# A change to a kernel

A Trainium2 kernel in Tile for eight cores. Each change is traced through the code before it is run; then its result is given, and at the end why.

## The reference

~~~python
import numpy as np
import jax
import jax.numpy as jnp
def _softmax(x, axis=-1):
    return jax.nn.softmax(x, axis=axis)
def _gelu(x):
    return jax.nn.gelu(x, approximate=True)
def _silu(x):
    return jax.nn.silu(x)
def _sigmoid(x):
    return jax.nn.sigmoid(x)
def _layernorm(x, axis=-1, eps=1e-5):
    m = jnp.mean(x, axis=axis, keepdims=True)
    v = jnp.var(x, axis=axis, keepdims=True)
    return (x - m) / jnp.sqrt(v + eps)
def _scatter_add(tgt, idx, src, axis=0):
    return tgt.at[idx].add(src)
def _segment_sum(src, seg, n):
    return jax.ops.segment_sum(src, seg, n)
kernel_name = 'mk_rec_standalone_d1_rec_724ae1'
def setup_float32(seed: int = 0):
    np.random.seed(seed)
    _w = jnp.asarray
    def _rec_inputs():
        import jax
        import jax.numpy as jnp
        _rk = jax.random.key(0)
        r_feature_emb = 7.22013e-05 + 1.00017 * jax.random.normal(jax.random.fold_in(_rk, 1), (4096, 32, 64), jnp.float32)
        return r_feature_emb
    r_feature_emb = _rec_inputs()
    def _L0_rec_setup():
        import jax, jax.numpy as jnp
        import numpy as np
        from itertools import combinations
        NUM_FIELDS = 32
        EMBED = 64
        PAIRS = np.array(list(combinations(range(NUM_FIELDS), 2)), dtype=np.int32)
        key = jax.random.key(0)
        k1, k2 = jax.random.split(key)
        feature_emb = jax.random.normal(k1, (4096, NUM_FIELDS, EMBED), dtype=jnp.float32)
        W = jax.random.normal(k2, (PAIRS.shape[0], EMBED, EMBED), dtype=jnp.float32) * (1.0 / np.sqrt(EMBED))
        return {'feature_emb': feature_emb, 'W': W}
    _L0_rec_all = _L0_rec_setup()
    _L0_rec_in = {k: v for k, v in _L0_rec_all.items() if k in ('W', )}
    del _L0_rec_all
    return {
        "r_feature_emb": r_feature_emb,
        "L0_rec_W": _L0_rec_in["W"],
    }
def reference_float32(r_feature_emb, L0_rec_W):
    import jax
    import jax.numpy as jnp
    def _L0_rec_ref(feature_emb, W):
        import jax, jax.numpy as jnp
        import numpy as np
        from itertools import combinations
        NUM_FIELDS = 32
        EMBED = 64
        PAIRS = np.array(list(combinations(range(NUM_FIELDS), 2)), dtype=np.int32)
        idx_i = jnp.asarray(PAIRS[:, 0])
        idx_j = jnp.asarray(PAIRS[:, 1])
        v_i = feature_emb[:, idx_i, :]
        v_j = feature_emb[:, idx_j, :]
        proj = jnp.einsum('bpe,pfe->bpf', v_i, W)
        return proj * v_j
    y = _L0_rec_ref(r_feature_emb, L0_rec_W)
    return y
_drawn_inputs = setup_float32
def setup_float32(seed=0):
    import zlib
    import numpy as np
    out = dict(_drawn_inputs(seed))
    spreads = {}
    factors = {}
    for name, (base, spread) in spreads.items():
        noise = np.random.default_rng([zlib.crc32(name.encode()), seed]).standard_normal(out[name].shape)
        drawn = base * np.exp(spread * noise) if base else spread * noise
        out[name] = jnp.asarray(drawn.astype(out[name].dtype))
    for name, factor in factors.items():
        out[name] = (out[name] * factor).astype(out[name].dtype)
    return out
def setup_inputs():
    return {k: jnp.asarray(v).astype(jnp.bfloat16) for k, v in setup_float32(0).items()}
def reference(**inputs):
    out = reference_float32(**{k: v.astype(jnp.float32) for k, v in inputs.items()})
    return jax.tree.map(lambda v: v.astype(jnp.bfloat16), out)
~~~

## The kernel

This version passes the check below.

~~~python
from concourse import mybir
from concourse.libnrt import PhysicalAddress, get_dma_mask_from_physical, logical_to_physical_core_id
from concourse.masks import make_identity
NF = 32
E = 64
NP = 496
CP = 32
NT = 4
NB = 4
GROUPS = [list(range(8))]
BF = mybir.dt.bfloat16
F32 = mybir.dt.float32
OFF = [i * (NF - 1) - i * (i - 1) // 2 for i in range(NF)]
def input_shard_spec():
    return {"r_feature_emb": (("core_a", "core_b", "hbm"), None, None)}
def segments(p0, p1):
    out = []
    for i in range(NF - 1):
        lo, hi = max(p0, OFF[i]), min(p1, OFF[i] + NF - 1 - i)
        if lo < hi:
            out.append((i, lo, hi, i + 1 + lo - OFF[i]))
    return out
def chip_cores(arm):
    me = arm.logical % 8
    return me, [logical_to_physical_core_id(arm.logical - me + r, arm.node_id_4) for r in range(8)]
def kernel(tc, ins, outs):
    nc = tc.nc
    x = ins["r_feature_emb"].rearrange("(t b) f e -> t b (f e)", b=128)
    w = ins["L0_rec_W"].rearrange("p f e -> (p f) e")
    out = outs[0].rearrange("(k t b) p f -> k t b (p f)", b=128, t=NT)
    pid = nc.partition_id()
    root = pid == 0
    POOL = mybir.EngineType.Pool
    chunks = [(p, min(p + CP, NP)) for p in range(0, NP, CP)]
    with (
        tc.sbuf_pool(name="const", bufs=1) as const,
        tc.sbuf_pool(name="wn", bufs=2) as wn_pool,
        tc.sbuf_pool(name="wt", bufs=2) as wt_pool,
        tc.sbuf_pool(name="stage", bufs=4) as st_pool,
        tc.sbuf_pool(name="slots", bufs=1) as sl_pool,
        tc.psum_pool(name="pt", bufs=2) as pt_pool,
        tc.psum_pool(name="pm", bufs=3) as pm_pool,
    ):
        ident = const.tile([128, 128], BF, name="ident")
        make_identity(nc, ident[:])
        xs = [const.tile([128, NF * E], BF, name=f"x{t}") for t in range(NT)]
        xts = [const.tile([E, NF, 128], BF, name=f"xt{t}") for t in range(NT)]
        slots = [[sl_pool.tile([128, CP * E], BF, name=f"slot{b}_{p}") for p in range(8)] for b in range(NB)]
        def load_w(c):
            p0, p1 = chunks[c]
            rows = (p1 - p0) * E
            n = rows // 128
            wn = wn_pool.tile([128, CP // 2, E], BF, name="wn")
            nc.scalar.dma_start(out=wn[:, :n, :], in_=w[p0 * E : p1 * E, :].rearrange("(q s) e -> q s e", q=128))
            wt = wt_pool.tile([E, CP * E], BF, name="wt")
            wv = wt[:, :rows].rearrange("e (q s) -> e q s", q=128)
            for g in range(0, n, 8):
                m = min(8, n - g)
                ps = pt_pool.tile([E, 8, 128], BF, name="ps")
                for s in range(m):
                    nc.tensor.transpose(ps[:, s, :], wn[:, g + s, :], ident[:])
                nc.vector.tensor_copy(wv[:, :, g : g + m], ps[:, :m, :].rearrange("e s q -> e q s"))
            return wt
        def load_x(t):
            nc.sync.dma_start(out=xs[t][:], in_=x[t])
            for g in range(0, NF, 8):
                ps = pt_pool.tile([E, 8, 128], BF, name="ps")
                for s in range(8):
                    nc.tensor.transpose(ps[:, s, :], xs[t][:, (g + s) * E : (g + s + 1) * E], ident[:])
                nc.scalar.copy(xts[t][:, g : g + 8, :], ps[:])
        rnd = 0
        for c, (p0, p1) in enumerate(chunks):
            wt = load_w(c)
            cols = (p1 - p0) * E
            for t in range(NT):
                if c == 0:
                    load_x(t)
                st = st_pool.tile([128, CP * E], BF, name="st")
                for h in range(p0, p1, 16):
                    pm = pm_pool.tile([128, 1024], F32, name="pm")
                    for b in range(h, h + 16, 8):
                        for i, lo, hi, j in segments(b, b + 8):
                            nc.tensor.matmul(
                                pm[:, (lo - h) * E : (hi - h) * E],
                                xts[t][:, i, :],
                                wt[:, (lo - p0) * E : (hi - p0) * E],
                                start=True,
                                stop=True,
                            )
                    for i, lo, hi, j in segments(h, h + 16):
                        nc.vector.tensor_mul(
                            st[:, (lo - p0) * E : (hi - p0) * E],
                            pm[:, (lo - h) * E : (hi - h) * E],
                            xs[t][:, j * E : (j + hi - lo) * E],
                        )
                sl = slots[rnd % NB]
                with tc.collective(replica_groups=GROUPS, shared_outs=[s[:] for s in sl[1:]], sems=2, alternate_barrier_sems=True, stream=rnd % NB) as cc:
                    for arm in tc.SwitchCoreId([POOL], n=128):
                        me, phys = chip_cores(arm)
                        if me:
                            to = PhysicalAddress.from_phys(phys[0], node_id=arm.node_id_4)
                            cc.remote_dma(
                                sl[me][:, :cols],
                                st[:, :cols],
                                remote_sem=cc.sems[me // 4],
                                pid=to.pnc,
                                routing_id=to.rid,
                                dma_engine_mask=get_dma_mask_from_physical(arm.pa.phys, phys[0]),
                            )
                        else:
                            cc.wait_entry_barrier(synchronizes=[])
                            for g in (range(1, 4), range(4, 8)):
                                n = sum(get_dma_mask_from_physical(phys[p], phys[0]).bit_count() for p in g)
                                cc.wait_inc(cc.sems[g[0] // 4], n, acquire=[sl[p][:] for p in g])
                nc.scalar.dma_start(out=out[0, t][:, p0 * E : p1 * E], in_=st[:, :cols], cond=root)
                for p in range(1, 8):
                    nc.sync.dma_start(out=out[p, t][:, p0 * E : p1 * E], in_=sl[p][:, :cols], cond=root)
                rnd += 1
~~~

## The check

Each version is built for the chip and then run in the instruction-level simulator with its race detector on. The run must end, and the outputs must be finite and agree with the reference within bounds. A version can fail by a data race, a semaphore race, a deadlock, NaN or inf, wrong values, a read of memory that it has not written, or a refusal by the build. The simulator fills memory that was never written with NaN and refuses most reads of bytes that still belong to an earlier tile. Tile gives a tile its slot at its first write; tiles of one tag take their slots in the order in which the code first writes them, while other ready work may be reordered; a deadlock over slots is found when the kernel is built. The race detector takes semaphore waits and drains, with what follows from them, as order. Queue order serves between TensorE's matmuls and transposes, except in the row-tile case below; on another engine it does not order a compute instruction's write after an earlier compute instruction's read, whatever the distance. It also counts as data races, when nothing orders them, two engines on one PSUM bank and 32-partition quadrant, reads included; two matmuls from different row tiles of one tiling mode into one bank and quadrant; and two Pool instructions in which different Q7 cores both read or both write the same 16 partitions, the cores being counted from each operand's start partition. A wait on an engine's compute instruction covers its earlier compute instructions. Most reads of SBUF or PSUM bytes last written under another tensor's name are refused, padding included.

## Change 1, to the kernel above

~~~diff
--- before.py
+++ after.py
@@ -5,11 +5,14 @@
 E = 64
 NP = 496
 CP = 32
+SUB = 8
 NT = 4
 NB = 4
+LAG = 2
 GROUPS = [list(range(8))]
 BF = mybir.dt.bfloat16
 F32 = mybir.dt.float32
+ENG = mybir.EngineType
 OFF = [i * (NF - 1) - i * (i - 1) // 2 for i in range(NF)]
 def input_shard_spec():
     return {"r_feature_emb": (("core_a", "core_b", "hbm"), None, None)}
@@ -28,91 +31,155 @@
     x = ins["r_feature_emb"].rearrange("(t b) f e -> t b (f e)", b=128)
     w = ins["L0_rec_W"].rearrange("p f e -> (p f) e")
     out = outs[0].rearrange("(k t b) p f -> k t b (p f)", b=128, t=NT)
-    pid = nc.partition_id()
-    root = pid == 0
-    POOL = mybir.EngineType.Pool
     chunks = [(p, min(p + CP, NP)) for p in range(0, NP, CP)]
     with (
         tc.sbuf_pool(name="const", bufs=1) as const,
-        tc.sbuf_pool(name="wn", bufs=2) as wn_pool,
         tc.sbuf_pool(name="wt", bufs=2) as wt_pool,
-        tc.sbuf_pool(name="stage", bufs=4) as st_pool,
+        tc.sbuf_pool(name="stage", bufs=5) as st_pool,
         tc.sbuf_pool(name="slots", bufs=1) as sl_pool,
         tc.psum_pool(name="pt", bufs=2) as pt_pool,
         tc.psum_pool(name="pm", bufs=3) as pm_pool,
+        tc.manual_schedule(engines={ENG.SP, ENG.PE, ENG.Activation, ENG.DVE}),
     ):
         ident = const.tile([128, 128], BF, name="ident")
         make_identity(nc, ident[:])
         xs = [const.tile([128, NF * E], BF, name=f"x{t}") for t in range(NT)]
         xts = [const.tile([E, NF, 128], BF, name=f"xt{t}") for t in range(NT)]
-        slots = [[sl_pool.tile([128, CP * E], BF, name=f"slot{b}_{p}") for p in range(8)] for b in range(NB)]
-        def load_w(c):
+        slots = [[None] + [sl_pool.tile([128, CP * E], BF, name=f"slot{b}_{p}") for p in range(1, 8)] for b in range(NB)]
+        wns = {}
+        wn_ring = [const.tile([128, CP // SUB, 4, E], BF, name=f"wn{b}") for b in range(3)]
+        def load_w(c, engine, **kw):
             p0, p1 = chunks[c]
-            rows = (p1 - p0) * E
-            n = rows // 128
-            wn = wn_pool.tile([128, CP // 2, E], BF, name="wn")
-            nc.scalar.dma_start(out=wn[:, :n, :], in_=w[p0 * E : p1 * E, :].rearrange("(q s) e -> q s e", q=128))
-            wt = wt_pool.tile([E, CP * E], BF, name="wt")
-            wv = wt[:, :rows].rearrange("e (q s) -> e q s", q=128)
-            for g in range(0, n, 8):
-                m = min(8, n - g)
+            n = (p1 - p0) // SUB
+            wn = wns[c] = wn_ring[c % 3]
+            src = w[p0 * E : p1 * E, :].rearrange("(u q s) e -> q u (s e)", q=128, s=4)
+            step = 1 if c == 0 else n
+            for u in range(0, n, step):
+                engine.dma_start(
+                    out=wn[:, u : u + step].rearrange("q u s e -> q u (s e)"), in_=src[:, u : u + step], **kw
+                )
+        nc.sync.dma_start(out=xs[0][:, : 16 * E], in_=x[0][:, : 16 * E])
+        load_w(0, nc.scalar)
+        nc.sync.dma_start(out=xs[0][:, 16 * E :], in_=x[0][:, 16 * E :])
+        for t in range(1, NT):
+            nc.sync.dma_start(out=xs[t][:], in_=x[t])
+        pid = nc.partition_id()
+        root = pid == 0
+        peer = pid != 0
+        def flip_w(c, wt, u, copy):
+            ps = pt_pool.tile([E, 8, 128], BF, name="ps")
+            for s in range(4):
+                nc.tensor.transpose(ps[:, s, :], wns[c][:, u, s, :], ident[:])
+            copy(
+                wt[:, u * 512 : (u + 1) * 512].rearrange("e (q s) -> e q s", s=4),
+                ps[:, :4, :].rearrange("e s q -> e q s"),
+            )
+        done = set()
+        def flip_x(c, t):
+            new = [i for i, *_ in segments(*chunks[c]) if (t, i) not in done]
+            done.update((t, i) for i in new)
+            for g in range(0, len(new), 8):
+                part = new[g : g + 8]
                 ps = pt_pool.tile([E, 8, 128], BF, name="ps")
-                for s in range(m):
-                    nc.tensor.transpose(ps[:, s, :], wn[:, g + s, :], ident[:])
-                nc.vector.tensor_copy(wv[:, :, g : g + m], ps[:, :m, :].rearrange("e s q -> e q s"))
-            return wt
-        def load_x(t):
-            nc.sync.dma_start(out=xs[t][:], in_=x[t])
-            for g in range(0, NF, 8):
-                ps = pt_pool.tile([E, 8, 128], BF, name="ps")
-                for s in range(8):
-                    nc.tensor.transpose(ps[:, s, :], xs[t][:, (g + s) * E : (g + s + 1) * E], ident[:])
-                nc.scalar.copy(xts[t][:, g : g + 8, :], ps[:])
-        rnd = 0
-        for c, (p0, p1) in enumerate(chunks):
-            wt = load_w(c)
+                for k, i in enumerate(part):
+                    nc.tensor.transpose(ps[:, k, :], xs[t][:, i * E : (i + 1) * E], ident[:])
+                nc.scalar.copy(xts[t][:, part[0] : part[0] + len(part), :], ps[:, : len(part), :])
+        def project(c, t, wt, pm, h, b):
+            p0, p1 = chunks[c]
+            for i, lo, hi, j in segments(b, b + SUB):
+                nc.tensor.matmul(
+                    pm[:, (lo - h) * E : (hi - h) * E],
+                    xts[t][:, i, :],
+                    wt[:, (lo - p0) * E : (hi - p0) * E],
+                    start=True,
+                    stop=True,
+                )
+        def scale(c, t, st, pm, h, a, b):
+            p0, p1 = chunks[c]
+            for i, lo, hi, j in segments(a, b):
+                nc.vector.tensor_mul(
+                    st[:, (lo - p0) * E : (hi - p0) * E],
+                    pm[:, (lo - h) * E : (hi - h) * E],
+                    xs[t][:, j * E : (j + hi - lo) * E],
+                )
+        def store(k, c, t, src, a, b):
+            p0, p1 = chunks[c]
+            nc.sync.dma_start(
+                out=out[k, t][:, a * E : b * E], in_=src[:, (a - p0) * E : (b - p0) * E], cond=root
+            )
+        def exchange(rnd, c, t, st):
+            p0, p1 = chunks[c]
             cols = (p1 - p0) * E
-            for t in range(NT):
-                if c == 0:
-                    load_x(t)
-                st = st_pool.tile([128, CP * E], BF, name="st")
-                for h in range(p0, p1, 16):
-                    pm = pm_pool.tile([128, 1024], F32, name="pm")
-                    for b in range(h, h + 16, 8):
-                        for i, lo, hi, j in segments(b, b + 8):
-                            nc.tensor.matmul(
-                                pm[:, (lo - h) * E : (hi - h) * E],
-                                xts[t][:, i, :],
-                                wt[:, (lo - p0) * E : (hi - p0) * E],
-                                start=True,
-                                stop=True,
+            sl = slots[rnd % NB]
+            lender = c % 7 + 1 if t == 1 and c + 1 < len(chunks) else None
+            lent = [wns[c + 1][:]] if lender else []
+            with tc.collective(
+                replica_groups=GROUPS,
+                shared_outs=[s[:] for s in sl[1:]] + lent,
+                sems=2,
+                alternate_barrier_sems=True,
+                stream=rnd % NB,
+            ) as cc:
+                for arm in tc.SwitchCoreId([ENG.Pool], n=128):
+                    me, phys = chip_cores(arm)
+                    if me:
+                        to = PhysicalAddress.from_phys(phys[0], node_id=arm.node_id_4)
+                        how = dict(
+                            remote_sem=cc.sems[me // 4],
+                            pid=to.pnc,
+                            routing_id=to.rid,
+                            dma_engine_mask=get_dma_mask_from_physical(arm.pa.phys, phys[0]),
+                        )
+                        if me == lender:
+                            cc.remote_dma(lent[0], lent[0], **how)
+                        cc.remote_dma(sl[me][:, :cols], st[:, :cols], **how)
+                    else:
+                        cc.wait_entry_barrier(synchronizes=[])
+                        for g in (range(1, 4), range(4, 8)):
+                            n = sum(
+                                get_dma_mask_from_physical(phys[p], phys[0]).bit_count() * (2 if p == lender else 1)
+                                for p in g
                             )
-                    for i, lo, hi, j in segments(h, h + 16):
-                        nc.vector.tensor_mul(
-                            st[:, (lo - p0) * E : (hi - p0) * E],
-                            pm[:, (lo - h) * E : (hi - h) * E],
-                            xs[t][:, j * E : (j + hi - lo) * E],
-                        )
-                sl = slots[rnd % NB]
-                with tc.collective(replica_groups=GROUPS, shared_outs=[s[:] for s in sl[1:]], sems=2, alternate_barrier_sems=True, stream=rnd % NB) as cc:
-                    for arm in tc.SwitchCoreId([POOL], n=128):
-                        me, phys = chip_cores(arm)
-                        if me:
-                            to = PhysicalAddress.from_phys(phys[0], node_id=arm.node_id_4)
-                            cc.remote_dma(
-                                sl[me][:, :cols],
-                                st[:, :cols],
-                                remote_sem=cc.sems[me // 4],
-                                pid=to.pnc,
-                                routing_id=to.rid,
-                                dma_engine_mask=get_dma_mask_from_physical(arm.pa.phys, phys[0]),
-                            )
-                        else:
-                            cc.wait_entry_barrier(synchronizes=[])
-                            for g in (range(1, 4), range(4, 8)):
-                                n = sum(get_dma_mask_from_physical(phys[p], phys[0]).bit_count() for p in g)
-                                cc.wait_inc(cc.sems[g[0] // 4], n, acquire=[sl[p][:] for p in g])
-                nc.scalar.dma_start(out=out[0, t][:, p0 * E : p1 * E], in_=st[:, :cols], cond=root)
-                for p in range(1, 8):
-                    nc.sync.dma_start(out=out[p, t][:, p0 * E : p1 * E], in_=sl[p][:, :cols], cond=root)
-                rnd += 1
+                            got = [sl[p][:] for p in g] + (lent if lender in g else [])
+                            cc.wait_inc(cc.sems[g[0] // 4], n, acquire=got)
+        def drain(rnd, c, t):
+            for p in range(1, 8):
+                store(p, c, t, slots[rnd % NB][p], *chunks[c])
+        rounds = [(c, t) for c in range(len(chunks)) for t in range(NT)]
+        wt = None
+        for rnd, (c, t) in enumerate(rounds):
+            p0, p1 = chunks[c]
+            n = (p1 - p0) // SUB
+            if t == 0:
+                wt = wt_pool.tile([E, CP * E], BF, name="wt")
+                if c:
+                    for u in range(n):
+                        flip_w(c, wt, u, nc.scalar.copy)
+            if t == 0 and c + 1 < len(chunks):
+                load_w(c + 1, nc.gpsimd, cond=peer)
+            flip_x(c, t)
+            st = st_pool.tile([128, CP * E], BF, name="st")
+            first = rnd == 0
+            if first:
+                flip_w(c, wt, 0, nc.vector.tensor_copy)
+            for h in range(p0, p1, 2 * SUB):
+                pm = pm_pool.tile([128, 2 * SUB * E], F32, name="pm")
+                for b in (h, h + SUB):
+                    if first and b + SUB < p1:
+                        flip_w(c, wt, (b + SUB - p0) // SUB, nc.scalar.copy)
+                    project(c, t, wt, pm, h, b)
+                    if first:
+                        scale(c, t, st, pm, h, b, b + SUB)
+                        if h == p0:
+                            store(0, c, t, st, b, b + SUB)
+                if not first:
+                    scale(c, t, st, pm, h, h, h + 2 * SUB)
+                if c == 0 and (rnd or h > p0):
+                    store(0, c, t, st, h, h + 2 * SUB)
+            if c:
+                store(0, c, t, st, p0, p1)
+            exchange(rnd, c, t, st)
+            if rnd >= LAG:
+                drain(rnd - LAG, *rounds[rnd - LAG])
+        for k in range(len(rounds) - LAG, len(rounds)):
+            drain(k, *rounds[k])
~~~

### Trace

1. Hunks in order.
 - Constants: `SUB = 8`, `LAG = 2`, `ENG`.
 - Pools: `wn` pool dropped, `stage` 4 to 5, `tc.manual_schedule` on SP, PE, Activation, DVE.
 - Tiles: slot 0 of each bank dropped; `wn_ring` of three const tiles [128, 4, 4, 64].
 - `load_w`: new row layout, engine and `cond` as arguments; x loads moved up front; `peer = pid != 0`.
 - `flip_w`, `flip_x`: transposes on tag `ps`, copies on ScalarE or VectorE.
 - `project`, `scale`, `store`: split from the old loop; all stores on SP.
 - `exchange`: `lent` tile in `shared_outs`, a second `remote_dma` from the lender, doubled count.
 - Main loop: drains two rounds late, tail drains.

2. Weight layout. Rows are split `(u q s)` with q=128, s=4, so row r = 512u + 4q + s. A full chunk has 2048 rows, u = 0..3; the last has 16 pairs, 1024 rows, u = 0..1. The transpose of `wns[c][:, u, s, :]` puts [64, 128] into `ps[:, s, :]`, and the copy goes to `wt[:, u*512:(u+1)*512]` viewed as `e q s`, column 512u + 4q + s. That equals the row number, so `wt` holds W[p, f, e] at column (p, f), as `project` uses it. Each transpose writes 128 bf16 at unit step, an aligned even run, which the Trainium skill's PSUM page says lands in place.

3. Which xts columns exist before use? `flip_x(c, t)` transposes fields not yet in `done`. Chunk 0 (pairs 0..31) has i = 0, 1, since OFF[1] = 31. Chunk 1 (32..63) has i = 1, 2, with OFF[2] = 61, so new = [2]. Chunk 15 (480..495) has i = 25..30; 25 starts at 475 and was done in chunk 14. Fields increase and done ones are a prefix, so each `part` is contiguous and `part[0] + len(part)` is right. `segments` of each block of 8 is a subset of the chunk's fields. Every field is flipped before its first matmul.

4. Round 0. `flip_w(0,...,0)` precedes the loop; b = 0, 8, 16 flip u = 1, 2, 3, each before the project that reads it at b = 8, 16, 24. `scale(b, b+8)` reads the bank just written: 8 pairs × 64 × 4 bytes = 2 KiB. The next project writes the other bank. Stores cover 0..8, 8..16, then 16..32 through `rnd or h > p0`. Rounds 1..3 store 16 at a time and c > 0 whole chunks. No output column of core 0 is missed.

5. PSUM: `ps` is 8×128×2 = 2 KiB, two slots; `pm` 4 KiB, three slots; 2 + 6 = 8 banks, as before. Does any matmul cross a bank? `segments(b, b+8)` bounds each to 512 columns within one bank. Segments sharing a bank all use `start=True` on disjoint columns; no segment is accumulated after another clears bits, so the data stand. ScalarE and VectorE reads against TensorE writes within one tile are ordered by Tile's tracking.

6. SBUF falls: four slot tiles of 4 KiB go and the `wn` pool's 4 KiB goes, against 6 KiB of ring and one 4 KiB stage. No space question.

7. Who writes `wn` on core 0? Chunk 0 is loaded by every core. For c+1 ≥ 1, `load_w(c + 1, nc.gpsimd, cond=peer)` is skipped on core 0. At t == 1 of chunk c the lender, `c % 7 + 1`, sends `cc.remote_dma(lent[0], lent[0], **how)` into core 0's same tile. `flip_w(c+1)` comes at round 4(c+1), after round 4c+1. Core 0's `wait_inc` acquires `lent`, and the collective lists it in `shared_outs`, so the later transposes depend on it. Chunk 1: lender 1, sent in round 1, read in round 4. Chunk 15: c = 14, lender 1, round 57, read in round 60.

8. Does the lender send unwritten bytes? For chunk 15 only u = 0, 1 are loaded, but `lent[0]` is all four. Ring index 15 % 3 = 0 was fully loaded for chunk 12 on every peer, under the same tensor name. Stale halves travel, but `n = 2` at chunk 15 leaves them unread. Ring entries 1 and 2 are first loaded by full chunks.

9. Counts. Can core 0 pass its wait before both DMAs land? The group containing the lender counts its mask bits twice, on `cc.sems[me // 4]`; both DMAs use the same `how`, hence the same semaphore and mask. Group 1..3 goes to semaphore 0, group 4..7 to semaphore 1, agreeing with `me // 4`. Waiting for the exact total leaves no partial sum that satisfies it.

10. Overwrite of `wn` on core 0: the write for chunk c+1 hits ring (c+1) % 3, last read by chunk c-2's transposes in round 4(c-2). Because `lent` is in `shared_outs`, the entry barrier for it covers core 0's earlier accesses just as it does slots. On a peer, the GpSimd load of chunk c+1 overwrites chunk c-2, whose send was in round 4(c-3)+1; that source read is traced on a named tile and the load conflicts with it.

11. Deadlock? Exchange r uses slots r % 4, freed by drain(r-4), issued on SP in round r-2, before exchange r. Stage tile r reuses r-5, whose send needs core 0's drain of round r-9, issued long before. SP in round r waits on collective r-2, already issued. TensorE at round 4c waits for round 4c-3, whose stage tile its own earlier matmuls feed. On core 0, Pool's waits concern rounds whose sends depend only on earlier work. The tail drains 62 and 63 follow the last exchange. No cycle.

12. Operand legality: ScalarE copies PSUM to bf16 SBUF, and no GpSimd operand is in PSUM. A conditional DMA on the GpSimd queue and a comparison `pid != 0` are new; the Trainium skill does not say how the builder takes them, and the printed lines show the equality form on two other queues.

13. Weighing: layout, counts, slot distances and initial writes all close. The riskiest new access is the lender's write into core 0's `wn` ring, closed by `shared_outs=[s[:] for s in sl[1:]] + lent` with `acquire=got`. What remains is builder behaviour around a tile that is both source and shared output, and the conditional load. The forecast is a pass.

Verdict before the run: it passes the check (chance of passing: 73 in 100).

### Result

The version passed the check.

## Why change 1 passed

A near version read memory that it had not written, or went out of bounds:

~~~text
concourse.bass_interp.WorkerFailure: Worker process crashed during simulation: 2 (exit code 1)
Worker 2 raised RuntimeError: Attempt to read data for sbuf tensor wn_11243 (id: 129) accessed memory that's potentially conflicting with
- wn_8854 (line 54, id: 111)
~~~

From that version to this one:

~~~diff
--- before.py
+++ after.py
@@ -35,5 +35,4 @@
     with (
         tc.sbuf_pool(name="const", bufs=1) as const,
-        tc.sbuf_pool(name="wn", bufs=3) as wn_pool,
         tc.sbuf_pool(name="wt", bufs=2) as wt_pool,
         tc.sbuf_pool(name="stage", bufs=5) as st_pool,
@@ -49,8 +48,9 @@
         slots = [[None] + [sl_pool.tile([128, CP * E], BF, name=f"slot{b}_{p}") for p in range(1, 8)] for b in range(NB)]
         wns = {}
+        wn_ring = [const.tile([128, CP // SUB, 4, E], BF, name=f"wn{b}") for b in range(3)]
         def load_w(c, engine, **kw):
             p0, p1 = chunks[c]
             n = (p1 - p0) // SUB
-            wn = wns[c] = wn_pool.tile([128, CP // SUB, 4, E], BF, name="wn")
+            wn = wns[c] = wn_ring[c % 3]
             src = w[p0 * E : p1 * E, :].rearrange("(u q s) e -> q u (s e)", q=128, s=4)
             step = 1 if c == 0 else n
~~~

The weak point is the last W chunk. Chunk 15 covers pairs 480 to 495, so `n = (p1 - p0) // SUB` is 2 and `load_w` fills only u = 0 and 1 of a tile with four. Yet lender 1, at c = 14, t = 1, runs `cc.remote_dma(lent[0], lent[0], **how)` over the whole tile, because `lent = [wns[c + 1][:]]`. Half of what it reads was not written for this chunk.

`wn_ring[c % 3]` keeps that read legal. Chunk 15 takes entry 0, a const tile last filled in all four u by chunk 12 on every peer, so u = 2 and 3 hold old bytes under the same tensor's name. Core 0 never uses them, since `for u in range(n)` stops at 2.

In the near version each chunk called `wn_pool.tile(...)` with `bufs=3`, which made a new tensor in the reused slot. There the unloaded half still belonged to the earlier tile. The message shows this: worker 2 fails on a read of `wn_11243` that conflicts with `wn_8854`. The message names no chunk and does not say which core worker 2 is. By the code these are chunks 15 and 12, since only chunk 15 leaves part of its tile unloaded and `bufs=3` puts it in the slot that chunk 12 had. The deciding rule, that most reads of bytes last written under another tensor's name are refused, comes from the check and the message.

The trace in hindsight. Step 8 decided it: whole-tile lending of a half-loaded chunk 15, made legal by one ring tile's name. Step 13 ranked the write into core 0's ring as riskiest instead.

Step 11 is right that the send of r-5 needs core 0's drain of round r-9: both rounds use bank (r-5) % 4, and that drain is issued in round r-7. It is loose in "Pool's waits": `cc.wait_inc` only declares the count and by itself holds no engine; core 0's later use of the buffers in `acquire=got`, as in the drains and the transposes, is among what waits for it. The conclusion stands.

Step 10 rested on a guess about what the entry barrier covers, and step 12 on the builder's handling of `cond=peer`. The pass settles both for the simulator and build; a chip run is not run.

To carry over. When a whole tile is sent or read but the last chunk fills only part of it, check whether the rest was written earlier under that same tensor's name: a fixed const tile keeps the name, a pool tile made anew per chunk does not.
